# A change to a kernel

A Trainium2 kernel in Tile for eight cores. Each change is traced through the code before it is run; then its result is given, and at the end why.

## The inputs

From the reference program:

~~~python
kernel_name = 'mk_audio_tower_d1_tok_audfeat1024_r4_6f4d16'
~~~

The reference program's inputs, by name, type and shape, before any split over the cores:

~~~text
x: bfloat16 [8, 750, 256]
L0_tok_conv_w: bfloat16 [256, 256, 2]
L0_tok_conv_b: bfloat16 [256]
L0_tok_ln_gamma: bfloat16 [256]
L0_tok_ln_beta: bfloat16 [256]
L0_attn_Wq: bfloat16 [1024, 256]
L0_attn_Wk: bfloat16 [256, 256]
L0_attn_Wv: bfloat16 [256, 256]
L0_attn_Wo: bfloat16 [256, 1024]
L0_ffn_wg1: bfloat16 [256, 64]
L0_ffn_bg1: bfloat16 [64]
L0_ffn_wg2: bfloat16 [64, 8]
L0_ffn_w_in: bfloat16 [8, 256, 512]
L0_ffn_w_out: bfloat16 [8, 512, 256]
~~~

## The kernel

This version passes the check below. Lines that stand in the diff are not repeated here, as marked.

~~~python
import concourse.bass as bass
from concourse import mybir
F32 = mybir.dt.float32
BF16 = mybir.dt.bfloat16
F16 = mybir.dt.float16
ACT = mybir.ActivationFunctionType
ALU = mybir.AluOpType
AX = mybir.AxisListType
NT = 3
L = 750
S = 375
D = 256
# ... lines 13 to 18 stand in the diff
    nc = tc.nc
    pe, dve, act, pool, sp = nc.tensor, nc.vector, nc.scalar, nc.gpsimd, nc.sync
    out = outs[0]
    with (
# ... lines 23 to 34 stand in the diff
        warm = ct([128, 512], BF16, "warm")
        x_sb = ct([128, NT, 512], BF16, "x_sb")
        cw_sb = ct([128, 2, 512], BF16, "cw_sb")
        cb0 = ct([128, D], BF16, "cb0")
        on0 = ct([128, 128], BF16, "on0")
        nhalf = ct([128, 1], F32, "nhalf")
        econ = ct([128, NE], F32, "econ")
        dve.memset(idb[:], 0.0)
        dve.memset(cb0[:], 0.0)
        dve.memset(warm[:], 0.0)
        dve.memset(idl[:], 0.0)
        dve.memset(x_sb[:, 2, :], 0.0)
        dve.memset(on0[:], 1.0)
# ... lines 48 to 54 stand in the diff
        gam = ct([128, D], BF16, "gam")
        bet = ct([128, D], BF16, "bet")
        with tc.manual_schedule(engines={mybir.EngineType.Pool}):
            def eye(t, v):
                pool.affine_select(out=t[:], in_=t[:], compare_op=ALU.not_equal, fill=v, base=0,
                                   pattern=[[-1, 128]], channel_multiplier=1)
            eye(idb, 1.0)
            eye(idl, 0.5)
            pool.dma_start(out=gam[:], in_=ins["L0_tok_ln_gamma"][:].partition_broadcast(128))
            pool.dma_start(out=bet[:], in_=ins["L0_tok_ln_beta"][:].partition_broadcast(128))
            eye(idh, 1.0)
        xv = ins["x"].rearrange("a (t k) c -> (a t) (k c)", k=2)
        wq_sb = ct([128, 8, D], BF16, "wq_sb")
        wk_sb = ct([128, 2, D], BF16, "wk_sb")
        wv_sb = ct([128, 2, D], BF16, "wv_sb")
        wo_sb = ct([128, 2, 1024], BF16, "wo_sb")
        wg1 = ct([128, 2, 64], BF16, "wg1")
        bg1b = ct([64, 1], BF16, "bg1b")
        wg2b = ct([64, NE], BF16, "wg2b")
        win = ct([128, NE, 2, 512], BF16, "win")
        wout = ct([128, NE, 4, D], BF16, "wout")
        with tc.manual_schedule(engines={mybir.EngineType.SP}):
            sp.dma_start(out=x_sb[:, 0, :], in_=xv[0:128])
            act.dma_start(out=cw_sb[:], in_=ins["L0_tok_conv_w"].rearrange("(h p) i k -> p h (i k)", p=128))
            sp.dma_start(out=cb0[0:1, :], in_=ins["L0_tok_conv_b"].rearrange("(a c) -> a c", a=1))
            sp.dma_start(out=x_sb[:, 1, :], in_=xv[128:256])
            sp.dma_start(out=x_sb[0:LAST, 2, :], in_=xv[256:S])
            sp.dma_start(out=wq_sb[:], in_=ins["L0_attn_Wq"].rearrange("(m p) c -> p m c", p=128))
            sp.dma_start(out=wk_sb[:], in_=ins["L0_attn_Wk"].rearrange("(h p) c -> p h c", p=128))
            sp.dma_start(out=wv_sb[:], in_=ins["L0_attn_Wv"].rearrange("(h p) c -> p h c", p=128))
            sp.dma_start(out=wo_sb[:], in_=ins["L0_attn_Wo"].rearrange("(h p) c -> p h c", p=128))
            sp.dma_start(out=wg1[:], in_=ins["L0_ffn_wg1"].rearrange("(k p) g -> p k g", p=128))
            sp.dma_start(out=bg1b[:], in_=ins["L0_ffn_bg1"].rearrange("(g o) -> g o", o=1))
            sp.dma_start(out=wg2b[:], in_=ins["L0_ffn_wg2"][:, :])
            for e in range(0, NE, 2):
                for ee in range(2):
                    sp.dma_start(out=win[:, e + ee], in_=ins["L0_ffn_w_in"][e + ee].rearrange("(k p) f -> p k f", p=128))
                for ee in range(2):
                    sp.dma_start(out=wout[:, e + ee], in_=ins["L0_ffn_w_out"][e + ee].rearrange("(f p) d -> p f d", p=128))
# ... lines 94 to 100 stand in the diff
        cwT = ct([128, 4, D], BF16, "cwT")
        cwv = cw_sb[:].rearrange("p h (i k) -> p h k i", k=2)
        xT = ct([128, NT, 4, 128], BF16, "xT")
        h_sb = ct([128, NT, D], F32, "h_sb")
        xnT = ct([128, NT, 2, 128], BF16, "xnT")
        def xpose_x(i, copy):
            transposes([x_sb[:, i, j * 128:(j + 1) * 128] for j in range(4)], xT[:, i], copy)
        def stat_a(src, name):
            st = wk.tile([128, 6], F32, name=name + "st")
            dve.bn_stats(out=st[:], in_=src)
            mv = wk.tile([128, 2], F32, name=name + "mv")
            dve.bn_aggr(out=mv[:], in_=st[:])
            ve = wk.tile([128, 1], F32, name=name + "v")
            dve.tensor_scalar(out=ve[:], in0=mv[:, 1:2], scalar1=EPS, scalar2=None, op0=ALU.add)
            r = wk.tile([128, 1], F32, name=name + "r")
            pool.tensor_tensor(out=r[:], in0=ve[:], in1=nhalf[:], op=ALU.pow)
            return mv, r
        def stat_n(mv, r, name):
            nmr = wk.tile([128, 1], F32, name=name + "m")
# ... lines 120 to 126 stand in the diff
        def conv_main(i, ps):
# ... lines 128 to 136 stand in the diff
        pool.memset(V[:, :, :, 64:65], 1.0)
# ... lines 138 to 163 stand in the diff
                act.copy(out=wqT[:, kc, xx * 512:(xx + 1) * 512].rearrange("c (j u d) -> c u j d", u=2, j=4),
                         in_=pt[:, xx * 4:(xx + 1) * 4, :].rearrange("c m o -> c (m o)").rearrange("c (u j d) -> c u j d", u=2, j=4))
# ... lines 166 to 190 stand in the diff
            warmup(1)
# ... lines 192 to 392 stand in the diff
~~~

## The check

Each version is built for the chip and then run in the instruction-level simulator with its race detector on. The run must end, and the outputs must be finite and agree with the reference within bounds. A version can fail by a data race, a semaphore race, a deadlock, NaN or inf, wrong values, a read of memory that it has not written, or a refusal by the build. The simulator fills memory that was never written with NaN and refuses most reads of bytes that still belong to an earlier tile. Tile gives a tile its slot at its first write; tiles of one tag take their slots in the order in which the code first writes them, while other ready work may be reordered; a deadlock over slots is found when the kernel is built. The race detector takes semaphore waits and drains, with what follows from them, as order. Queue order serves between TensorE's matmuls and transposes, except in the row-tile case below; on another engine it does not order a compute instruction's write after an earlier compute instruction's read, whatever the distance. It also counts as data races, when nothing orders them, two engines on one PSUM bank and 32-partition quadrant, reads included; two matmuls from different row tiles of one tiling mode into one bank and quadrant; and two Pool instructions in which different Q7 cores both read or both write the same 16 partitions, the cores being counted from each operand's start partition. A wait on an engine's compute instruction covers its earlier compute instructions. Most reads of SBUF or PSUM bytes last written under another tensor's name are refused, padding included.

## Change 1, to the kernel above

~~~diff
--- before.py
+++ after.py
@@ -13,6 +13,21 @@
 NE = 8
 EPS = 1e-5
 LAST = S - 2 * 128
+ORDER = """
+bn1 zg2 ag1 bgc:A ep1 Qc0b hz2 S0:0 wo1:0 Vc0 th0:A pw1 bn2 S1:1 nm1 ag2 xn1:A ep2 mk0 th1:A xnT1:1 xnc1 pw2 A0.0 Q1a:0 woc1:A mk1 A0.1 nm2
+K1:0 A0.2 Q1b:1 xn2:A Kc1 A0.3 V1:1 A1.0 Qc1b:A xnT2:1 A0.4 Vc1:A S5:1 A1.1 xnc2 T0:0 A1.2 th5:A Qc1a K2:0 V2:1 A1.3 Kc2:A S2:0 A1.4 mk5
+Vc2:A Q2a:1 ex0:A A5.0 T1:1 th2:A A5.1 PV0:01 ex1:A N0.0 S3:0 mk2 N0.1 T5:0 Qc2a:A A2.0 PV1:01 ex5:A S8:1 N1.0 A2.1 th8:A N1.1 T2:1 th3:A
+mk8 S7:1 PV5:0 ex2:A A8.0 mk3 S4:0 N5.0 oT0:0 A8.1 th4:A A3.0 PV2:1 T8:1 oc0:A mk4 N2.0 S9:0 A3.1 th9:A A4.0 T3:0 th7:A mk9 S6:0 N2.1 A4.1
+ex3:A W0:1 mk7 A9.0 th6:A A7.0 Q2b:1 ex8:A mk6 h0.0 T4:0 A9.1 Qc2b:A PV8:1 A6.0 ex4:A T9:1 N8.0 S10:0 A6.1 S11:1 ex9:A N8.1 T6:0 h0.1 N5.1
+th10:A PV3:1 h0.2 A7.1 PV9:0 ex6:A h0.3 S13:0 mk10 N9.0 N3.0 N9.1 T7:1 N3.1 th13:A hp0 PV4:0 A10.0 PV6:1 ex7:A S12:0 y0 mk13 A10.1 yT0:0
+th12:A N4.0 yc0 T10:1 N6.0 N4.1 th11:A mk12 G0.0:0 N6.1 A13.0 ex10:A mk11 A12.0 PV7:0 ge0.0:A r0:1 A13.1 oT1:0 A11.0 G0.2:1 A12.1 A11.1
+T12:1 oc1 ge0.2:A G0.3:0 N7.0 N7.1 rg0:A T13:0 ge0.3:A rl0:0 PV10:1 l0.0 G0.1:1 l0.1 N10.0 l0.2 N10.1 lp0 H0.0:0 ge0.1:A W1:1 ex12:A g0.0
+g0.1 g0.2 g0.3 ac0.0 ex13:A h1.0 T11:1 h1.1 PV12:0 ex11:A PV13:1 h1.2 N12.0 h1.3 N13.0 N12.1 hp1 N13.1 PV11:0 y1 H0.1:1 N11.0 N11.1 yT1:0
+oT2:1 ac0.1 H0.2:0 oc2:A yc1 r1:1 G1.0:0 ac0.2 rg1:A G1.3:1 ge1.0:A rl1:0 W2:1 l1.0 l1.1 ge1.3:A l1.2 lp1 G1.1:0 h2.0 h2.1 H1.0:0 h2.2
+ge1.1:A h2.3 g1.0 hp2 g1.1 g1.2 G1.2:1 y2 g1.3 ac1.0 yT2:0 H1.1:1 ge1.2:A yc2 r2:0 G2.0:0 ac1.1 rg2:A rl2:0 G2.1:1 ge2.0:A l2.0 l2.1 l2.2
+lp2 H1.2:1 ge2.1:A H2.0:0 ac1.2 G2.2:0 g2.0 g2.1 g2.2 g2.3 ac2.0 H2.1:1 ge2.2:A G2.3:1 ac2.1 H2.2:0 ge2.3:A H1.3:1 ac2.2 ac1.3 H2.3:0 H0.3:1
+ac2.3 ac0.3
+""".split()
 def input_shard_spec():
     return {"x": (("core_a", "core_b", "hbm"), None, None)}
 def kernel(tc, ins, outs):
@@ -23,12 +38,17 @@
         tc.tile_pool(name="const", bufs=1) as const,
         tc.tile_pool(name="wk", bufs=3) as wk,
         tc.tile_pool(name="att", bufs=4) as att,
-        tc.tile_pool(name="psS", bufs=2, space=bass.MemoryType.PSUM) as psS,
-        tc.tile_pool(name="psT", bufs=2, space=bass.MemoryType.PSUM) as psT,
-        tc.tile_pool(name="psM", bufs=2, space=bass.MemoryType.PSUM) as psM,
+        tc.tile_pool(name="ps", bufs=1, space=bass.MemoryType.PSUM) as psum,
     ):
         def ct(shape, dt, name):
             return const.tile(shape, dt, name=name)
+        turn = {"s": 0, "m": 0, "t": 0}
+        def bank(kind, slot=None, dt=None):
+            if slot is None:
+                slot = turn[kind]
+                turn[kind] = 1 - slot
+            shape, std = {"s": ([128, 2, 512], F32), "m": ([128, 512], F32), "t": ([128, 8, 128], BF16)}[kind]
+            return psum.tile(shape, dt or std, name="%s%d" % (kind, slot))
         idb = ct([128, 128], BF16, "idb")
         idl = ct([128, 128], BF16, "idl")
         idh = ct([128, 128], F16, "idh")
@@ -48,7 +68,7 @@
         dve.memset(nhalf[:], -0.5)
         dve.memset(idh[:], 0.0)
         dve.memset(econ[:], 2.718281828459045)
-        wps = psM.tile([128, 512], F32, name="m")
+        wps = bank("m")
         def warmup(n):
             for _ in range(n):
                 pe.matmul(wps[:], lhsT=warm[:, 0:128], rhs=warm[:], start=True, stop=True)
@@ -94,7 +114,7 @@
         bg1 = ct([64, 1], F32, "bg1")
         wg2 = ct([64, NE], F32, "wg2")
         def transposes(blocks, dst, copy, dt=BF16, ident=None):
-            pt = psT.tile([128, 8, 128], BF16, name="pt")
+            pt = bank("t")
             for k, b in enumerate(blocks):
                 pe.transpose(pt[:, k, :], b, idb[:])
             copy(out=dst, in_=pt[:, 0:len(blocks), :])
@@ -120,7 +140,7 @@
             dve.scalar_tensor_tensor(out=nmr[:], in0=mv[:, 0:1], scalar=-1.0, in1=r[:], op0=ALU.mult, op1=ALU.mult)
             return nmr
         def conv_pre(i):
-            ps = psM.tile([128, 512], F32, name="m")
+            ps = bank("m")
             for j in range(4):
                 pe.matmul(ps[:, (j % 2) * 128:(j % 2 + 1) * 128], lhsT=xT[:, i, j, :], rhs=idl[:], start=(j == 0), stop=False)
             return ps
@@ -128,9 +148,6 @@
             for j in range(4):
                 pe.matmul(ps[:, 0:D], lhsT=xT[:, i, j, :], rhs=cwT[:, j, :], start=False, stop=False)
             pe.matmul(ps[:, 0:D], lhsT=on0[:], rhs=cb0[:], start=False, stop=True)
-        def ln_apply(src, name, dst):
-            mv, r = stat_a(src, name)
-            dve.tensor_scalar(out=dst, in0=src, scalar1=mv[:, 0:1], scalar2=r[:], op0=ALU.subtract, op1=ALU.mult)
         QT = ct([128, NT, 8, 128], BF16, "QT")
         KT = ct([128, 2, NT, 128], BF16, "KT")
         V = ct([128, NT, 4, 65], BF16, "V")
@@ -138,26 +155,28 @@
         wqT = ct([128, 2, 1024], BF16, "wqT")
         wkvT = ct([128, 2, 512], BF16, "wkvT")
         woT = ct([128, 8, D], BF16, "woT")
-        def qkv(i, cq):
-            ps = psM.tile([128, 512], F32, name="m")
-            qs = psS.tile([128, 2, 512], F32, name="s")
-            qv = qs[:].rearrange("p x (j n) -> p x j n", j=4)
+        def qkv_k(i):
+            kp = bank("m")
             for xx in range(2):
                 for kc in range(2):
-                    pe.matmul(ps[:, xx * 128:(xx + 1) * 128], lhsT=wkvT[:, kc, xx * 128:(xx + 1) * 128], rhs=xnT[:, i, kc, :],
+                    pe.matmul(kp[:, xx * 128:(xx + 1) * 128], lhsT=wkvT[:, kc, xx * 128:(xx + 1) * 128], rhs=xnT[:, i, kc, :],
                               start=(kc == 0), stop=(kc == 1))
-            for m in range(8):
-                xx, j = divmod(m, 4)
+            dve.tensor_copy(out=KT[:, :, i, :], in_=kp[:, 0:256].rearrange("p (x n) -> p x n", x=2))
+        def qkv_q(i, xx):
+            qs = bank("s")
+            for j in range(4):
+                m = xx * 4 + j
                 for kc in range(2):
-                    pe.matmul(qs[:, xx, j * 128:(j + 1) * 128], lhsT=wqT[:, kc, m * 128:(m + 1) * 128], rhs=xnT[:, i, kc, :], start=(kc == 0), stop=(kc == 1))
+                    pe.matmul(qs[:, 0, j * 128:(j + 1) * 128], lhsT=wqT[:, kc, m * 128:(m + 1) * 128], rhs=xnT[:, i, kc, :],
+                              start=(kc == 0), stop=(kc == 1))
+            return qs
+        def qkv_v(i):
+            vp = bank("m")
             for kc in range(2):
-                pe.matmul(ps[:, 256:512], lhsT=xnT[:, i, kc, :], rhs=wkvT[:, kc, 256:512], start=(kc == 0), stop=(kc == 1))
-            dve.tensor_copy(out=KT[:, :, i, :], in_=ps[:, 0:256].rearrange("p (x n) -> p x n", x=2))
-            cq[0](out=QT[:, i, 0:4, :], in_=qv[:, 0])
-            dve.tensor_copy(out=V[:, i, :, 0:64], in_=ps[:, 256:512].rearrange("p (g d) -> p g d", g=4))
-            cq[1](out=QT[:, i, 4:8, :], in_=qv[:, 1])
+                pe.matmul(vp[:, 0:256], lhsT=xnT[:, i, kc, :], rhs=wkvT[:, kc, 256:512], start=(kc == 0), stop=(kc == 1))
+            return vp
         def wq_prep(kc):
-            pt = psT.tile([128, 8, 128], BF16, name="pt")
+            pt = bank("t")
             for m in range(8):
                 pe.transpose(pt[:, m, :], wq_sb[:, m, kc * 128:(kc + 1) * 128], idb[:])
             for xx in range(2):
@@ -166,25 +185,17 @@
         def wkv_prep():
             transposes([w[:, hh, kc * 128:(kc + 1) * 128] for kc in range(2) for w in (wk_sb, wv_sb) for hh in range(2)],
                        wkvT[:].rearrange("p k (m c) -> p (k m) c", m=4), act.copy)
-        def wo_prep():
-            for ch in range(2):
-                transposes([wo_sb[:, ch, m * 128:(m + 1) * 128] for m in range(8)],
-                           woT[:, :, ch * 128:(ch + 1) * 128], act.copy)
+        def wo_prep(ch):
+            transposes([wo_sb[:, ch, m * 128:(m + 1) * 128] for m in range(8)],
+                       woT[:, :, ch * 128:(ch + 1) * 128], act.copy)
         EV, EA, EP = dve.tensor_copy, act.copy, mybir.EngineType
         IDN = ACT.Identity
-        def ln_z(i, ps, mv, r):
-            nmr = stat_n(mv, r, "n0")
+        def ln_z(i, ps, nmr, r):
             z = wk.tile([128, D], F32, name="z")
             act.activation(out=z[:], in_=ps[:, 0:D], func=IDN, scale=r[:], bias=nmr[:])
             zg = wk.tile([128, D], F32, name="zg")
             pool.tensor_tensor(out=zg[:], in0=z[:], in1=gam[:], op=ALU.mult)
             pool.tensor_tensor(out=h_sb[:, i, :], in0=zg[:], in1=bet[:], op=ALU.add)
-        def front_z(i):
-            mv, r = stat_a(h_sb[:, i, :], "n1")
-            nmr = stat_n(mv, r, "n1")
-            xn = wk.tile([128, D], BF16, name="xn")
-            act.activation(out=xn[:], in_=h_sb[:, i, :], func=IDN, scale=r[:], bias=nmr[:])
-            transposes([xn[:, 0:128], xn[:, 128:256]], xnT[:, i], EV)
         with tc.manual_schedule(engines={EP.PE, EP.Activation, EP.DVE, EP.Pool}):
             warmup(4)
             xpose_x(0, EV)
@@ -192,201 +203,324 @@
             transposes([cwv[:, h, j // 2, (j % 2) * 128:(j % 2 + 1) * 128] for j in range(4) for h in range(2)],
                        cwT[:].rearrange("p j (h o) -> p (j h) o", h=2), EV)
             p0 = conv_pre(0)
-            xpose_x(1, EA)
+            xpose_x(1, EV)
+            xpose_x(2, EA)
             conv_main(0, p0)
-            wq_prep(0)
             p1 = conv_pre(1)
             conv_main(1, p1)
+            wq_prep(0)
             wq_prep(1)
-            xpose_x(2, EA)
             wkv_prep()
             mv0, r0 = stat_a(p0[:, 0:D], "n0")
             a0 = wk.tile([128, D], F32, name="a")
             dve.scalar_tensor_tensor(out=a0[:], in0=p0[:, 0:D], scalar=mv0[:, 0:1], in1=gam[:], op0=ALU.subtract, op1=ALU.mult)
             mv1, r1 = stat_a(p1[:, 0:D], "n0")
             dve.scalar_tensor_tensor(out=h_sb[:, 0, :], in0=a0[:], scalar=r0[:], in1=bet[:], op0=ALU.mult, op1=ALU.add)
-            mvx, rx = stat_a(h_sb[:, 0, :], "n1")
-            ln_z(1, p1, mv1, r1)
             p2 = conv_pre(2)
             conv_main(2, p2)
+            mvx, rx = stat_a(h_sb[:, 0, :], "n1")
+            nmr1 = stat_n(mv1, r1, "n0")
+            mv2, r2 = stat_a(p2[:, 0:D], "n0")
+            ln_z(1, p1, nmr1, r1)
+            wo_prep(0)
             xn0 = wk.tile([128, D], BF16, name="xn")
             dve.tensor_scalar(out=xn0[:], in0=h_sb[:, 0, :], scalar1=mvx[:, 0:1], scalar2=rx[:], op0=ALU.subtract, op1=ALU.mult)
+            nmr2 = stat_n(mv2, r2, "n0")
+            z2 = wk.tile([128, D], F32, name="z")
+            act.activation(out=z2[:], in_=p2[:, 0:D], func=IDN, scale=r2[:], bias=nmr2[:])
             transposes([xn0[:, 0:128], xn0[:, 128:256]], xnT[:, 0], EV)
-            qkv(0, (EA, EA))
-            mv2, r2 = stat_a(p2[:, 0:D], "n0")
-            ln_z(2, p2, mv2, r2)
+            qkv_k(0)
+            q0a = qkv_q(0, 0)
+            act.copy(out=QT[:, 0, 0:4, :], in_=q0a[:, 0].rearrange("p (j n) -> p j n", j=4))
+            q0b = qkv_q(0, 1)
+            v0 = qkv_v(0)
         SC = 1.0 / 8.0 / 30.0
         O_sb = [ct([128, 16, 64], BF16, "O%d" % i) for i in range(NT)]
         KA = KT[:].rearrange("p x t n -> p x (t n)")
         NJ = (4, 2, 1)
-        def stage_a(u):
-            i, xx, j0 = u
+        units = [(i, xx, j0) for i in range(NT) for xx in range(2) for j0 in range(0, 4, NJ[i])]
+        NU = len(units)
+        h2 = ct([128, NT, D], F32, "h2")
+        x2T = ct([128, NT, 2, 128], BF16, "x2T")
+        gates = ct([128, NT, NE], F32, "gates")
+        ob = [ct([128, D], BF16, "ob%d" % i) for i in range(NT)]
+        ev = [ct([128, 8, D], BF16, "ev%d" % i) for i in range(NT)]
+        tt = [ct([128, 2 * NJ[u[0]], (u[0] + 1) * 128], F16, "t%d" % n) for n, u in enumerate(units)]
+        T = {"Q0b": q0b, "V0": v0, "z2": z2}
+        ops = {}
+        def sm(shape, dt, name):
+            return wk.tile(shape, dt, name=name)
+        def copier(eng):
+            return act.copy if eng == "A" else dve.tensor_copy
+        def add(name, fn, *args):
+            ops[name] = lambda slot, eng: fn(name, slot, eng, *args)
+        def stat_ops(pre, names, src):
+            def f0(n, s, e):
+                T[pre + "st"] = sm([128, 6], F32, "st")
+                dve.bn_stats(out=T[pre + "st"][:], in_=src())
+            def f1(n, s, e):
+                T[pre + "mv"] = sm([128, 2], F32, "mv")
+                dve.bn_aggr(out=T[pre + "mv"][:], in_=T[pre + "st"][:])
+            def f2(n, s, e):
+                T[pre + "ve"] = sm([128, 1], F32, "ve")
+                dve.tensor_scalar(out=T[pre + "ve"][:], in0=T[pre + "mv"][:, 1:2], scalar1=EPS, scalar2=None, op0=ALU.add)
+            def f3(n, s, e):
+                T[pre + "r"] = sm([128, 1], F32, "rr")
+                pool.tensor_tensor(out=T[pre + "r"][:], in0=T[pre + "ve"][:], in1=nhalf[:], op=ALU.pow)
+            for n, f in zip(names, (f0, f1, f2, f3)):
+                add(n, f)
+        def f_zg2(n, s, e):
+            T["zg"] = sm([128, D], F32, "zg")
+            pool.tensor_tensor(out=T["zg"][:], in0=T["z2"][:], in1=gam[:], op=ALU.mult)
+        def f_hz2(n, s, e):
+            pool.tensor_tensor(out=h_sb[:, 2, :], in0=T["zg"][:], in1=bet[:], op=ALU.add)
+        add("zg2", f_zg2)
+        add("hz2", f_hz2)
+        def f_nm(n, s, e, i):
+            T[n] = sm([128, 1], F32, "nmr")
+            dve.scalar_tensor_tensor(out=T[n][:], in0=T["x%dmv" % i][:, 0:1], scalar=-1.0, in1=T["x%dr" % i][:], op0=ALU.mult, op1=ALU.mult)
+        def f_xn(n, s, e, i):
+            T[n] = sm([128, D], BF16, "xn")
+            act.activation(out=T[n][:], in_=h_sb[:, i, :], func=IDN, scale=T["x%dr" % i][:], bias=T["nm%d" % i][:])
+        def f_tr(n, s, e, blocks, ident, dt):
+            T[n] = bank("t", s, dt)
+            for k, b in enumerate(blocks()):
+                pe.transpose(T[n][:, k, :], b, ident[:])
+        def f_cp(n, s, e, src, dst, view):
+            copier(e)(out=dst(), in_=view(T[src]))
+        def halves(key):
+            return lambda: [T[key][:, 0:128], T[key][:, 128:256]]
+        def f_K(n, s, e, i):
+            T[n] = bank("m", s)
+            for xx in range(2):
+                for kc in range(2):
+                    pe.matmul(T[n][:, xx * 128:(xx + 1) * 128], lhsT=wkvT[:, kc, xx * 128:(xx + 1) * 128], rhs=xnT[:, i, kc, :],
+                              start=(kc == 0), stop=(kc == 1))
+        def f_Q(n, s, e, i, xx):
+            T[n] = bank("s", s)
+            for j in range(4):
+                m = xx * 4 + j
+                for kc in range(2):
+                    pe.matmul(T[n][:, 0, j * 128:(j + 1) * 128], lhsT=wqT[:, kc, m * 128:(m + 1) * 128], rhs=xnT[:, i, kc, :],
+                              start=(kc == 0), stop=(kc == 1))
+        def f_V(n, s, e, i):
+            T[n] = bank("m", s)
+            for kc in range(2):
+                pe.matmul(T[n][:, 0:256], lhsT=xnT[:, i, kc, :], rhs=wkvT[:, kc, 256:512], start=(kc == 0), stop=(kc == 1))
+        for i in range(NT):
+            if i:
+                stat_ops("x%d" % i, ["%s%d" % (k, i) for k in ("bn", "ag", "ep", "pw")], lambda i=i: h_sb[:, i, :])
+                add("nm%d" % i, f_nm, i)
+                add("xn%d" % i, f_xn, i)
+                add("xnT%d" % i, f_tr, halves("xn%d" % i), idb, BF16)
+                add("xnc%d" % i, f_cp, "xnT%d" % i, lambda i=i: xnT[:, i], lambda p: p[:, 0:2, :])
+                add("K%d" % i, f_K, i)
+                add("Kc%d" % i, f_cp, "K%d" % i, lambda i=i: KT[:, :, i, :], lambda p: p[:, 0:256].rearrange("p (x n) -> p x n", x=2))
+                add("Q%da" % i, f_Q, i, 0)
+                add("Q%db" % i, f_Q, i, 1)
+                add("Qc%da" % i, f_cp, "Q%da" % i, lambda i=i: QT[:, i, 0:4, :], lambda p: p[:, 0].rearrange("p (j n) -> p j n", j=4))
+                add("V%d" % i, f_V, i)
+            add("Qc%db" % i, f_cp, "Q%db" % i, lambda i=i: QT[:, i, 4:8, :], lambda p: p[:, 0].rearrange("p (j n) -> p j n", j=4))
+            add("Vc%d" % i, f_cp, "V%d" % i, lambda i=i: V[:, i, :, 0:64], lambda p: p[:, 0:256].rearrange("p (g d) -> p g d", g=4))
+        add("wo1", f_tr, lambda: [wo_sb[:, 1, m * 128:(m + 1) * 128] for m in range(8)], idb, BF16)
+        add("woc1", f_cp, "wo1", lambda: woT[:, :, 128:256], lambda p: p[:])
+        def f_bgc(n, s, e):
+            act.copy(out=bg1[:], in_=bg1b[:])
+            act.copy(out=wg2[:], in_=wg2b[:])
+        add("bgc", f_bgc)
+        def f_S(n, s, e, i, xx, j0):
             K = (i + 1) * 128
-            nj = NJ[i]
-            nh = 2 * nj
-            s = psS.tile([128, 2, 512], F32, name="s")
-            for jj in range(nj):
+            T[n] = bank("s", s)
+            for jj in range(NJ[i]):
                 for v in range(2):
-                    pe.matmul(s[:, v, jj * K:(jj + 1) * K], lhsT=QT[v * 64:(v + 1) * 64, i, xx * 4 + j0 + jj, :],
+                    pe.matmul(T[n][:, v, jj * K:(jj + 1) * K], lhsT=QT[v * 64:(v + 1) * 64, i, xx * 4 + j0 + jj, :],
                               rhs=KA[v * 64:(v + 1) * 64, xx, 0:K], start=True, stop=True)
-            t = att.tile([128, nh, K], F16, name="t%d" % i)
-            act.activation(out=t[:].rearrange("p (u j) k -> p u (j k)", u=2), in_=s[:, :, 0:nj * K], func=ACT.Tanh, scale=SC)
-            pool.affine_select(out=t[:, :, K - 128:K], in_=t[:, :, K - 128:K], compare_op=ALU.is_ge, fill=-100.0, base=0,
+        def f_th(n, s, e, k, i):
+            act.activation(out=tt[k][:].rearrange("p (u j) k -> p u (j k)", u=2), in_=T["S%d" % k][:, :, 0:NJ[i] * (i + 1) * 128],
+                           func=ACT.Tanh, scale=SC)
+        def f_mk(n, s, e, k, i):
+            K = (i + 1) * 128
+            nh = 2 * NJ[i]
+            pool.affine_select(out=tt[k][:, :, K - 128:K], in_=tt[k][:, :, K - 128:K], compare_op=ALU.is_ge, fill=-100.0, base=0,
                                pattern=[[0, nh], [-1, 128]], channel_multiplier=1)
             if i == 2:
-                pool.affine_select(out=t[:, :, 0:128], in_=t[:, :, 0:128], compare_op=ALU.is_gt, fill=-100.0, base=0,
+                pool.affine_select(out=tt[k][:, :, 0:128], in_=tt[k][:, :, 0:128], compare_op=ALU.is_gt, fill=-100.0, base=0,
                                    pattern=[[0, nh], [1, 128]], channel_multiplier=-1)
-            mx = att.tile([128, nh], F32, name="mx%d" % i)
-            if i == 2:
-                f1 = att.tile([128, nh, K], F16, name="f1%d" % i)
-                for hh in range(nh):
-                    dve.tensor_scalar(out=f1[:, hh, :], in0=t[:, hh, :], scalar1=0.0, scalar2=-1000.0, op0=ALU.add, op1=ALU.max,
-                                      accum_out=mx[:, hh:hh + 1])
-            else:
-                f1 = att.tile([128, nh, K // 2], F16, name="f1%d" % i)
-                dve.tensor_tensor(out=f1[:], in0=t[:, :, 0:K // 2], in1=t[:, :, K // 2:K], op=ALU.max)
-                f2 = att.tile([128, nh, K // 4], F16, name="f2%d" % i)
-                dve.tensor_tensor(out=f2[:], in0=f1[:, :, 0:K // 4], in1=f1[:, :, K // 4:K // 2], op=ALU.max)
-                dve.tensor_reduce(out=mx[:], in_=f2[:], axis=AX.X, op=ALU.max)
+        def f_fold1(n, s, e, k):
+            T["f1", k] = att.tile([128, 8, 64], F16, name="fa")
+            dve.tensor_tensor(out=T["f1", k][:], in0=tt[k][:, :, 0:64], in1=tt[k][:, :, 64:128], op=ALU.max)
+        def f_fold2(n, s, e, k):
+            T["f2", k] = att.tile([128, 8, 32], F16, name="fb")
+            dve.tensor_tensor(out=T["f2", k][:], in0=T["f1", k][:, :, 0:32], in1=T["f1", k][:, :, 32:64], op=ALU.max)
+        def f_red(n, s, e, k):
+            T["mx", k] = att.tile([128, 8], F16, name="mxa")
+            dve.tensor_reduce(out=T["mx", k][:], in_=T["f2", k][:], axis=AX.X, op=ALU.max)
+        def f_dup(n, s, e, k):
+            T["m2", k] = att.tile([128, 8, 2], F16, name="m2a")
+            dve.tensor_copy(out=T["m2", k][:], in_=T["mx", k][:].unsqueeze(2).to_broadcast([128, 8, 2]))
+        def f_sub0(n, s, e, k):
+            tv = tt[k][:].rearrange("p h (a b) -> p h a b", b=2)
+            dve.tensor_tensor(out=tv, in0=tv, in1=T["m2", k][:].unsqueeze(2).to_broadcast([128, 8, 64, 2]), op=ALU.subtract)
+        def f_max(n, s, e, k, i):
+            nh = 2 * NJ[i]
+            T["mx", k] = att.tile([128, nh], F32, name="mx%d" % i)
+            junk = att.tile([128, nh, (i + 1) * 128], F16, name="jk%d" % i)
             for hh in range(nh):
-                dve.tensor_scalar(out=t[:, hh, :], in0=t[:, hh, :], scalar1=mx[:, hh:hh + 1], scalar2=None, op0=ALU.subtract)
-            return (t,)
-        def stage_b(u, t):
-            i, xx, j0 = u
-            K = (i + 1) * 128
-            nj = NJ[i]
-            nh = 2 * nj
-            nb = i + 1
-            pt = psT.tile([128, 8, 128], F16, name="pt")
-            for hh in range(nh):
-                for b in range(nb):
-                    pe.transpose(pt[:, hh * nb + b, :], t[:, hh, b * 128:(b + 1) * 128], idh[:])
-            pT = att.tile([128, 8, 128], F16, name="pT")
-            act.activation(out=pT[:, 0:nh * nb, :], in_=pt[:, 0:nh * nb, :], func=ACT.Exp, scale=30.0)
-            og = O_sb[i][:].rearrange("p (x u j) d -> p x u j d", x=2, u=2)
-            for v0, nv in (((0, 1), (1, 1)) if i == 0 else ((0, 2),)):
-                o = psM.tile([128, 512], F32, name="m")
-                n = nv * nj
-                ov = o[:, 0:n * 65].rearrange("p (h d) -> p h d", h=n)
-                for q in range(n):
+                dve.tensor_scalar(out=junk[:, hh, :], in0=tt[k][:, hh, :], scalar1=0.0, scalar2=-1000.0, op0=ALU.add, op1=ALU.max,
+                                  accum_out=T["mx", k][:, hh:hh + 1])
+        def f_sub(n, s, e, k, i):
+            for hh in range(2 * NJ[i]):
+                dve.tensor_scalar(out=tt[k][:, hh, :], in0=tt[k][:, hh, :], scalar1=T["mx", k][:, hh:hh + 1], scalar2=None, op0=ALU.subtract)
+        def f_ex(n, s, e, k, i):
+            nblk = 2 * NJ[i] * (i + 1)
+            T["pT", k] = ct([128, nblk, 128], F16, "pT%d" % k)
+            act.activation(out=T["pT", k][:], in_=T["T%d" % k][:, 0:nblk, :], func=ACT.Exp, scale=30.0)
+        def parts(i):
+            return ((0, 1), (1, 1)) if i == 0 else ((0, 2),)
+        def f_PV(n, s, e, k, i, xx):
+            nj, nb = NJ[i], i + 1
+            T[n] = []
+            for sl, (v0, nv) in zip(s, parts(i)):
+                o = bank("m", sl)
+                cnt = nv * nj
+                ov = o[:, 0:cnt * 65].rearrange("p (h d) -> p h d", h=cnt)
+                for q in range(cnt):
                     hh = v0 * nj + q
                     for b in range(nb):
-                        pe.matmul(ov[:, q, :], lhsT=pT[:, hh * nb + b, :], rhs=V[:, b, 2 * xx + hh // nj, :],
+                        pe.matmul(ov[:, q, :], lhsT=T["pT", k][:, hh * nb + b, :], rhs=V[:, b, 2 * xx + hh // nj, :],
                                   start=(b == 0), stop=(b == nb - 1))
-                rc = att.tile([128, n, 1], F32, name="rc%d" % i)
+                T[n].append((v0, nv, cnt, ov))
+        def f_rc(n, s, e, k, i):
+            T["rc", k] = []
+            for v0, nv, cnt, ov in T["PV%d" % k]:
+                rc = att.tile([128, cnt, 1], F32, name="rc%d_%d" % (i, v0))
                 dve.reciprocal(out=rc[:], in_=ov[:, :, 64:65])
+                T["rc", k].append(rc)
+        def f_nrm(n, s, e, k, i, xx, j0):
+            nj = NJ[i]
+            og = O_sb[i][:].rearrange("p (x u j) d -> p x u j d", x=2, u=2)
+            for (v0, nv, cnt, ov), rc in zip(T["PV%d" % k], T["rc", k]):
                 dve.tensor_tensor(out=og[:, xx, v0:v0 + nv, j0:j0 + nj, :],
                                   in0=ov[:, :, 0:64].rearrange("p (u j) d -> p u j d", u=nv),
                                   in1=rc[:].rearrange("p (u j) o -> p u j o", u=nv).to_broadcast([128, nv, nj, 64]), op=ALU.mult)
-        h2 = ct([128, NT, D], F32, "h2")
-        x2T = ct([128, NT, 2, 128], BF16, "x2T")
-        gates = ct([128, NT, NE], F32, "gates")
-        def project(i):
+        for k, (i, xx, j0) in enumerate(units):
+            add("S%d" % k, f_S, i, xx, j0)
+            add("th%d" % k, f_th, k, i)
+            add("mk%d" % k, f_mk, k, i)
+            if i == 0:
+                for q, f in enumerate((f_fold1, f_fold2, f_red, f_dup, f_sub0)):
+                    add("A%d.%d" % (k, q), f, k)
+            else:
+                add("A%d.0" % k, f_max, k, i)
+                add("A%d.1" % k, f_sub, k, i)
+            add("T%d" % k, f_tr, lambda k=k, i=i: [tt[k][:, hh, b * 128:(b + 1) * 128] for hh in range(2 * NJ[i]) for b in range(i + 1)], idh, F16)
+            add("ex%d" % k, f_ex, k, i)
+            add("PV%d" % k, f_PV, k, i, xx)
+            add("N%d.0" % k, f_rc, k, i)
+            add("N%d.1" % k, f_nrm, k, i, xx, j0)
+        def f_W(n, s, e, i):
+            T[n] = bank("m", s)
+            for m in range(8):
+                pe.matmul(T[n][:, 0:D], lhsT=T["oTs%d" % i][:, m, :], rhs=woT[:, m, :], start=(m == 0), stop=(m == 7))
+        def f_oc(n, s, e, i):
+            T["oTs%d" % i] = ct([128, 8, 128], BF16, "oTs%d" % i)
+            copier(e)(out=T["oTs%d" % i][:], in_=T["oT%d" % i][:])
+        def f_h(n, s, e, i):
+            dve.tensor_tensor(out=h2[:, i, :], in0=T["W%d" % i][:, 0:D], in1=h_sb[:, i, :], op=ALU.add)
+        def f_y(n, s, e, i):
+            T[n] = sm([128, D], BF16, "xn2")
+            dve.tensor_scalar(out=T[n][:], in0=h2[:, i, :], scalar1=T["h%dmv" % i][:, 0:1], scalar2=T["h%dr" % i][:],
+                              op0=ALU.subtract, op1=ALU.mult)
+        def f_r(n, s, e, i):
+            T[n] = bank("m", s)
+            for kc in range(2):
+                pe.matmul(T[n][0:64, 0:128], lhsT=wg1[:, kc, :], rhs=x2T[:, i, kc, :], start=(kc == 0), stop=(kc == 1))
+        def f_rg(n, s, e, i):
+            T[n] = sm([64, 128], F32, "gT")
+            act.activation(out=T[n][:], in_=T["r%d" % i][0:64, 0:128], func=ACT.Gelu, bias=bg1[:], scale=1.0)
+        def f_rl(n, s, e, i):
+            T[n] = bank("m", s)
+            pe.matmul(T[n][:, 0:NE], lhsT=T["rg%d" % i][:], rhs=wg2[:], start=True, stop=True)
+        def f_l0(n, s, e, i):
+            T["lg", i] = sm([128, NE], F32, "lg")
+            dve.tensor_copy(out=T["lg", i][:], in_=T["rl%d" % i][:, 0:NE])
+        def f_l1(n, s, e, i):
+            T["m8", i] = sm([128, 8], F32, "m8")
+            dve.max(out=T["m8", i][:], in_=T["lg", i][:])
+        def f_l2(n, s, e, i):
+            T["dl", i] = sm([128, NE], F32, "dl")
+            dve.tensor_scalar(out=T["dl", i][:], in0=T["lg", i][:], scalar1=T["m8", i][:, 0:1], scalar2=None, op0=ALU.subtract)
+        def f_lp(n, s, e, i):
+            T["ex8", i] = sm([128, NE], F32, "ex8")
+            pool.tensor_tensor(out=T["ex8", i][:], in0=econ[:], in1=T["dl", i][:], op=ALU.pow)
+        def f_g0(n, s, e, i):
+            T["sm", i] = sm([128, 1], F32, "sm")
+            dve.tensor_reduce(out=T["sm", i][:], in_=T["ex8", i][:], axis=AX.X, op=ALU.add)
+        def f_g1(n, s, e, i):
+            T["rs", i] = sm([128, 1], F32, "rs")
+            dve.reciprocal(out=T["rs", i][:], in_=T["sm", i][:])
+        def f_g2(n, s, e, i):
+            T["sel", i] = sm([128, NE], F32, "sel")
+            dve.tensor_scalar(out=T["sel", i][:], in0=T["lg", i][:], scalar1=T["m8", i][:, 1:2], scalar2=T["rs", i][:],
+                              op0=ALU.is_ge, op1=ALU.mult)
+        def f_g3(n, s, e, i):
+            dve.tensor_tensor(out=gates[:, i, :], in0=T["ex8", i][:], in1=T["sel", i][:], op=ALU.mult)
+        def f_G(n, s, e, i, p):
+            T[n] = bank("s", s)
+            for ee in range(2):
+                for f in range(4):
+                    for kc in range(2):
+                        pe.matmul(T[n][:, ee, f * 128:(f + 1) * 128], lhsT=win[:, 2 * p + ee, kc, f * 128:(f + 1) * 128],
+                                  rhs=x2T[:, i, kc, :], start=(kc == 0), stop=(kc == 1))
+        def f_ge(n, s, e, i, p):
+            T[n] = att.tile([128, 2, 4, 128], BF16, name="hT")
+            act.activation(out=T[n][:].rearrange("p e f n -> p e (f n)"), in_=T["G%d.%d" % (i, p)][:], func=ACT.Gelu)
+        def f_H(n, s, e, i, p):
+            T[n] = bank("m", s)
+            for ee in range(2):
+                for f in range(4):
+                    pe.matmul(T[n][:, ee * D:(ee + 1) * D], lhsT=T["ge%d.%d" % (i, p)][:, ee, f, :], rhs=wout[:, 2 * p + ee, f, :],
+                              start=(f == 0), stop=(f == 3))
+        accs = {}
+        seen = {i: 0 for i in range(NT)}
+        def f_ac(n, s, e, i, p):
+            for ee in range(2):
+                seen[i] += 1
+                acc = accs.get(i, h2[:, i, :])
+                dst = ob[i][:] if seen[i] == NE else sm([128, D], F32, "acc")[:]
+                x = 2 * p + ee
+                dve.scalar_tensor_tensor(out=dst, in0=T["H%d.%d" % (i, p)][:, ee * D:(ee + 1) * D], scalar=gates[:, i, x:x + 1],
+                                         in1=acc, op0=ALU.mult, op1=ALU.add)
+                accs[i] = dst
+            if seen[i] == NE:
+                send(i)
+        for i in range(NT):
             of = O_sb[i][:].rearrange("p h d -> p (h d)")
-            oT = wk.tile([128, 8, 128], BF16, name="oT")
-            transposes([of[:, m * 128:(m + 1) * 128] for m in range(8)], oT[:], dve.tensor_copy)
-            ps = psM.tile([128, 512], F32, name="m")
-            for m in range(8):
-                pe.matmul(ps[:, 0:D], lhsT=oT[:, m, :], rhs=woT[:, m, :], start=(m == 0), stop=(m == 7))
-            dve.tensor_tensor(out=h2[:, i, :], in0=ps[:, 0:D], in1=h_sb[:, i, :], op=ALU.add)
-            xn2 = wk.tile([128, D], BF16, name="xn2")
-            ln_apply(h2[:, i, :], "n2", xn2[:])
-            transposes([xn2[:, 0:128], xn2[:, 128:256]], x2T[:, i], dve.tensor_copy)
-        def route(i):
-            ps = psM.tile([128, 512], F32, name="m")
-            for kc in range(2):
-                pe.matmul(ps[0:64, 0:128], lhsT=wg1[:, kc, :], rhs=x2T[:, i, kc, :], start=(kc == 0), stop=(kc == 1))
-            gT = wk.tile([64, 128], F32, name="gT")
-            act.activation(out=gT[:], in_=ps[0:64, 0:128], func=ACT.Gelu, bias=bg1[:], scale=1.0)
-            lp = psM.tile([128, 512], F32, name="m")
-            pe.matmul(lp[:, 0:NE], lhsT=gT[:], rhs=wg2[:], start=True, stop=True)
-            lg = wk.tile([128, NE], F32, name="lg")
-            dve.tensor_copy(out=lg[:], in_=lp[:, 0:NE])
-            mx = wk.tile([128, 8], F32, name="mx8")
-            dve.max(out=mx[:], in_=lg[:])
-            dl = wk.tile([128, NE], F32, name="dl")
-            dve.tensor_scalar(out=dl[:], in0=lg[:], scalar1=mx[:, 0:1], scalar2=None, op0=ALU.subtract)
-            ex = wk.tile([128, NE], F32, name="ex")
-            pool.tensor_tensor(out=ex[:], in0=econ[:], in1=dl[:], op=ALU.pow)
-            sm = wk.tile([128, 1], F32, name="sm")
-            dve.tensor_reduce(out=sm[:], in_=ex[:], axis=AX.X, op=ALU.add)
-            rs = wk.tile([128, 1], F32, name="rs")
-            dve.reciprocal(out=rs[:], in_=sm[:])
-            sel = wk.tile([128, NE], F32, name="sel")
-            dve.tensor_scalar(out=sel[:], in0=lg[:], scalar1=mx[:, 1:2], scalar2=rs[:], op0=ALU.is_ge, op1=ALU.mult)
-            dve.tensor_tensor(out=gates[:, i, :], in0=ex[:], in1=sel[:], op=ALU.mult)
-        ob = [ct([128, D], BF16, "ob%d" % i) for i in range(NT)]
-        def moe(i):
-            acc = h2[:, i, :]
-            for e0 in range(0, NE, 2):
-                hp = psS.tile([128, 2, 512], F32, name="s")
-                for ee in range(2):
-                    for f in range(4):
-                        for kc in range(2):
-                            pe.matmul(hp[:, ee, f * 128:(f + 1) * 128], lhsT=win[:, e0 + ee, kc, f * 128:(f + 1) * 128],
-                                      rhs=x2T[:, i, kc, :], start=(kc == 0), stop=(kc == 1))
-                hT = att.tile([128, 2, 4, 128], BF16, name="hT")
-                act.activation(out=hT[:].rearrange("p e f n -> p e (f n)"), in_=hp[:], func=ACT.Gelu)
-                op = psM.tile([128, 512], F32, name="m")
-                for ee in range(2):
-                    for f in range(4):
-                        pe.matmul(op[:, ee * D:(ee + 1) * D], lhsT=hT[:, ee, f, :], rhs=wout[:, e0 + ee, f, :],
-                                  start=(f == 0), stop=(f == 3))
-                for ee in range(2):
-                    e = e0 + ee
-                    if e == NE - 1:
-                        dst = ob[i][:]
-                    else:
-                        nacc = wk.tile([128, D], F32, name="acc")
-                        dst = nacc[:]
-                    dve.scalar_tensor_tensor(out=dst, in0=op[:, ee * D:(ee + 1) * D], scalar=gates[:, i, e:e + 1],
-                                             in1=acc, op0=ALU.mult, op1=ALU.add)
-                    acc = dst
-        ev = [ct([128, 8, D], BF16, "ev%d" % i) for i in range(NT)]
-        def send(cc, i):
-            inc = cc.remote_dma_broadcast_einops(ev[i][:], ob[i][:], remote_sem=cc.sems[i], repeat="R p f -> S p R f")
-            cc.wait_inc(cc.sems[i], inc, acquire=[ev[i][:]])
-            n = 128 if i < 2 else LAST
-            sp.dma_start(out=out[:, i * 128:i * 128 + n, :].rearrange("r p f -> p r f"), in_=ev[i][0:n])
-        units = {i: [(i, xx, j0) for xx in range(2) for j0 in range(0, 4, NJ[i])] for i in range(NT)}
-        pend = []
-        def drain(depth):
-            while len(pend) > depth:
-                v, st = pend.pop(0)
-                stage_b(v, *st)
-        def push(us, depth=3):
-            for u in us:
-                pend.append((u, stage_a(u)))
-                drain(depth)
+            add("oT%d" % i, f_tr, lambda of=of: [of[:, m * 128:(m + 1) * 128] for m in range(8)], idb, BF16)
+            add("oc%d" % i, f_oc, i)
+            add("W%d" % i, f_W, i)
+            add("h%d.0" % i, f_h, i)
+            stat_ops("h%d" % i, ["h%d.1" % i, "h%d.2" % i, "h%d.3" % i, "hp%d" % i], lambda i=i: h2[:, i, :])
+            add("y%d" % i, f_y, i)
+            add("yT%d" % i, f_tr, halves("y%d" % i), idb, BF16)
+            add("yc%d" % i, f_cp, "yT%d" % i, lambda i=i: x2T[:, i], lambda p: p[:, 0:2, :])
+            for n, f in (("r%d", f_r), ("rg%d", f_rg), ("rl%d", f_rl), ("l%d.0", f_l0), ("l%d.1", f_l1), ("l%d.2", f_l2), ("lp%d", f_lp),
+                         ("g%d.0", f_g0), ("g%d.1", f_g1), ("g%d.2", f_g2), ("g%d.3", f_g3)):
+                add(n % i, f, i)
+            for p in range(4):
+                for c, f in (("G", f_G), ("ge", f_ge), ("H", f_H), ("ac", f_ac)):
+                    add("%s%d.%d" % (c, i, p), f, i, p)
         with (
-            tc.manual_schedule(engines={EP.Activation}),
-            tc.collective(replica_groups=[list(range(8))], shared_outs=[e[:] for e in ev], sems=NT) as cc,
+            tc.manual_schedule(engines={EP.PE, EP.Activation, EP.DVE, EP.Pool}),
+            tc.collective(replica_groups=[list(range(8))], shared_outs=[v[:] for v in ev], sems=NT) as cc,
         ):
-            push(units[0][:1])
-            front_z(1)
-            push(units[0][1:])
-            front_z(2)
-            qkv(1, (EA, EA))
-            push(units[1][:1])
-            wo_prep()
-            push(units[1][1:2])
-            qkv(2, (EA, EA))
-            push(units[1][2:])
-            push(units[2][:2])
-            project(0)
-            push(units[2][2:5])
-            project(1)
-            push(units[2][5:])
-            drain(0)
-            project(2)
-            act.copy(out=bg1[:], in_=bg1b[:])
-            act.copy(out=wg2[:], in_=wg2b[:])
-            route(0)
-            moe(0)
-            send(cc, 0)
-            route(1)
-            moe(1)
-            send(cc, 1)
-            route(2)
-            moe(2)
-            send(cc, 2)
+            def send(i):
+                inc = cc.remote_dma_broadcast_einops(ev[i][:], ob[i][:], remote_sem=cc.sems[i], repeat="R p f -> S p R f")
+                cc.wait_inc(cc.sems[i], inc, acquire=[ev[i][:]])
+                n = 128 if i < 2 else LAST
+                sp.dma_start(out=out[:, i * 128:i * 128 + n, :].rearrange("r p f -> p r f"), in_=ev[i][0:n])
+            for item in ORDER:
+                name, _, rest = item.partition(":")
+                slots = [int(ch) for ch in rest if ch.isdigit()]
+                eng = "A" if "A" in rest else "D"
+                ops[name](slots if name.startswith("PV") else (slots[0] if slots else None), eng)
~~~

### Trace

1. Inventory in diff order.
   - ORDER: a fixed list of operation names, slots and "A" marks.
   - Pools: psS, psT and psM become one pool with bufs=1 and tags s0, s1, m0, m1, t0, t1. wk stays at bufs=3 and att at bufs=4.
   - wps, transposes, conv_pre, wq_prep: tiles now come from `bank`.
   - ln_apply and front_z are removed; qkv is split into qkv_k, qkv_q, qkv_v.
   - Preamble: reordered; it leaves q0b, v0 and z2 for ORDER.
   - Main part: closures that fill `ops`; new const tiles tt, pT, oTs; wk tags st, mv, ve, rr, nmr, acc; att tags fa, fb, mxa, m2a, jk, hT.
   - End: PE, ACT, DVE and Pool run under `manual_schedule`, and ORDER is executed.

2. PSUM size. s tiles are 2×512×4 = 4096 bytes, two banks each; m is 2048 and t is 8×128×2 = 2048. The total is 4 + 2 + 2 = 8 banks, all of PSUM. The F16 form of t has the same size.

3. Preamble turns. wps takes m0, p0 m1, p1 m0, p2 m1, kp m0, vp m1. p2 is first written after `a0`, the last reader of p0. kp is written after `ln_z(1, p1, ...)`, and vp after z2's activation and the bn_stats of p2. t alternates, each with its copy inside `transposes` or wq_prep. q0a takes s0 and is copied; q0b takes s1 and is left to Qc0b, while v0 in m1 is left to Vc0.

4. s slots in ORDER: does any new writer precede the last reader of the old tile? s0 goes S0/th0, Q1a/Qc1a, S2/th2, S3/th3, S4/th4, S9/th9, S6/th6, S10/th10, S13/th13, S12/th12, G0.0/ge0.0, G0.3/ge0.3, G1.0/ge1.0, G1.1/ge1.1, G2.0/ge2.0, G2.2/ge2.2. s1 goes Qc0b, S1/th1, Q1b/Qc1b, S5/th5, Q2a/Qc2a, S8/th8, S7/th7, Q2b/Qc2b, S11/th11, G0.2/ge0.2, G0.1/ge0.1, G1.3/ge1.3, G1.2/ge1.2, G2.1/ge2.1, G2.3/ge2.3. Each reader stands before the next writer.

5. m slots, first, middle and last trips. K1:0 follows the KT copy; V1:1 follows Vc0. PV0:01 follows Kc2 and Vc2. PV5:0 holds m0 until N5.1, and the next m0 writer is PV9:0, after N5.1. W0:1 follows N2.1, PV8:1 follows h0.0. Late: H1.2:1 after ac1.1, H2.0:0 after l2.0, H2.1:1 after ac1.2, H2.2:0 after ac2.0, H1.3:1 after ac2.1, H2.3:0 after ac2.2, H0.3:1 after ac1.3. No cycle is found there.

6. t slots. wo1:0/woc1, T0/ex0, T5/ex5, oT0/oc0, T3/ex3, T4/ex4, T6/ex6, yT0/yc0, oT1/oc1 on t0; xnT1/xnc1, xnT2/xnc2, T1/ex1, T2/ex2, T8/ex8, T9/ex9, T7/ex7, T10/ex10, T12/ex12, T11/ex11, oT2/oc2 on t1. These alternate properly.

7. Producers before consumers. S5 needs QT columns 4..7 and K of block 1: Qc1b and Kc1 precede it. S10 needs Qc2b, which stands before it. oT1 needs N2.1 to N5.1, all earlier. T13 follows A13.1, and mk13 precedes A13.0. W0 needs woc1, done early.

8. Row tiles: S writes v=0 and v=1 from rows 0 and 64, into `T[n][:, v, ...]`, so into two different banks. No clash of row tiles in a bank.

9. New operands. `f_sub0` views tt as [128, 8, 64, 2] against a broadcast of m2, in SBUF on DVE. `f_red` writes a max, not a sum, to F16. The PSUM operands of f_nrm, f_h and f_ac are one tensor input each. Pool touches SBUF only. tt and pT add 24576 bytes each, oTs 6144.

10. hT, tag of 4 buffers. ge0.3 is held until H0.3, nearly the last item. Live counts: 0.0, 0.2, 0.3, then H0.0, then 0.1 gives 3; after H0.1 and H0.2 only 0.3; then 1.0 and 1.3 give 3; after H1.0, 1.1 gives 3; after H1.1, 1.2 gives 3, and 2.0 gives 4 (0.3, 1.3, 1.2, 2.0). H1.2 precedes ge2.1, which gives 4 again. With slots taken from a free pool this just fits.

11. acc: the same question, with 3 buffers. The line is `dst = ob[i][:] if seen[i] == NE else sm([128, D], F32, "acc")[:]`; all three i share tag "acc" in wk. Each ac op makes two tiles, and the second instruction reads the first tile through `in1=acc`. The order of the ac items is ac0.0, ac0.1, ac0.2, ac1.0, ac1.1, ac1.2, ac2.0, ac2.1, ac2.2, ac1.3, ac2.3, ac0.3.

12. Run by hand. ac0.0 to ac0.2 write a1..a6; a6 stays live, since its reader is the first instruction of ac0.3. ac1.0 writes b1 and b2: a6, b1, b2 are 3 slots, and b1 frees after b2. ac1.1 and ac1.2 go on to b6, at most 3 at a time. Left live: a6 and b6, whose reader is the first of ac1.3.

13. ac2.0, first instruction: in1 is h2, dst c1, so a6, b6, c1 fill all 3 slots. Second instruction: reads c1, writes c2, which needs a fourth slot. c1 frees only after this very instruction; b6 frees at ac1.3 and a6 at ac0.3, both later.

14. Can DVE run ac1.3 or ac0.3 first? `tc.manual_schedule(engines={EP.PE, EP.Activation, EP.DVE, EP.Pool})` fixes DVE's order to the code's, and every ac is on DVE. Nor does `ob` relieve it: it is chosen only at seen 8. The old moe(i) ran one chain at a time and needed two slots, so the interleaving is what exceeds three.

15. Other wk tags: st, mv, ve, rr, nmr have short lives. x1 and x2 statistics are used before the h ones; three slots suffice. lg, m8, ex8 have one tile per i, three in all.

16. Weighing: the PSUM slots and hT close; acc does not. The wait for c2's slot is a cycle on every schedule and does not depend on data, so it should be found while the kernel is built, ahead of any race or value fault. The forecast is a deadlock over slots of tag "acc".

Verdict before the run: it deadlocks (chance of passing: 4 in 100).

### Result

The version deadlocked.

~~~text
concourse.bass_interp.DeadlockException: Deadlock detected!
Tile acc_1536 (needed by I-1537, InstTensorScalarPtr from kernel.py::492) is waiting for a slot of tag 'acc' (without tag= or offset=, a tile's tag is its name) of pool 'wk' (bufs=3); all of that tag's slots are held by acc_1305, acc_1508, acc_1534.
Tile m0_1570 (needed by I-1571, InstMatmult from kernel.py::482) is waiting for a slot of tag 'm0' (without tag= or offset=, a tile's tag is its name) of pool 'ps' (bufs=1); all of that tag's slots are held by m0_1497.
If the tiles on a line above must be live at the same time, raise bufs= for their tag or give some of them another tag.
Core 0, ins I-1567, InstTensorScalarPtr from kernel.py::492 deadlocked waiting for instruction I-1537, InstTensorScalarPtr from kernel.py::492 to complete in instruction I-1567
Core 0, ins I-1569, InstTensorScalarPtr from kernel.py::492 deadlocked waiting for instruction I-1567, InstTensorScalarPtr from kernel.py::492 to complete in instruction I-1569
Core 0, ins I-1572, InstMatmult from kernel.py::482 deadlocked waiting for instruction I-1571, InstMatmult from kernel.py::482 to start in instruction I-1572
Core 0, ins I-1573, InstMatmult from kernel.py::482 deadlocked waiting for instruction I-1572, InstMatmult from kernel.py::482 to start in instruction I-1573
Core 0, ins I-1577, InstMatmult from kernel.py::482 deadlocked waiting for instruction I-1
~~~

## Trying a fix

Steps 11 to 14 found it: acc_1305 and acc_1508 are the parked sums of chains 0 and 1, acc_1534 is the first sum of ac2.0, and acc_1536 is its second. m0_1570, the tile of H2.2, waits behind H2.0's m0_1497, which ac2.0 still has to read. Running sums need storage per chain, which h2 already gives.

~~~diff
--- before.py
+++ after.py
@@ -482,15 +482,13 @@
                     pe.matmul(T[n][:, ee * D:(ee + 1) * D], lhsT=T["ge%d.%d" % (i, p)][:, ee, f, :], rhs=wout[:, 2 * p + ee, f, :],
                               start=(f == 0), stop=(f == 3))
-        accs = {}
         seen = {i: 0 for i in range(NT)}
         def f_ac(n, s, e, i, p):
             for ee in range(2):
                 seen[i] += 1
-                acc = accs.get(i, h2[:, i, :])
-                dst = ob[i][:] if seen[i] == NE else sm([128, D], F32, "acc")[:]
+                acc = h2[:, i, :]
+                dst = ob[i][:] if seen[i] == NE else acc
                 x = 2 * p + ee
                 dve.scalar_tensor_tensor(out=dst, in0=T["H%d.%d" % (i, p)][:, ee * D:(ee + 1) * D], scalar=gates[:, i, x:x + 1],
                                          in1=acc, op0=ALU.mult, op1=ALU.add)
-                accs[i] = dst
             if seen[i] == NE:
                 send(i)
~~~

Tag acc disappears, so no chain waits for a slot and 3072 bytes per partition are freed. Each sum but a chain's last overwrites the F32 slice of h2 that it reads, element for element. The statistics and y of each i, the other readers of h2, stand before its first ac. A recount of hT peaks at 4, and the m slots close. The remaining risk is a race or wrong value that the deadlock hid in the rewritten schedule. Chance of passing: 84 in 100.

The patched version passed the check.

The run confirms that the `acc` cycle is gone and that no second fault showed in the check; the patched version was not run on a chip. The patch cures the fault: summing into `h2[:, i, :]` needs no slot. It gives up separate tiles for the sums and the residual value in `h2`, which no later item reads otherwise. A tag per chain, `"acc%d" % i`, would also end the cycle, if its slots fit in SBUF.

## Why change 1 failed

The rule, from how Tile gives slots to a tag: a tag must have at least as many slots as tiles that must live together, here four against three. Tiles of one tag are first written in the code's order, so the later items that would free the parked tiles cannot go ahead of the blocked write.

In the kernel before the change, `moe(i)` ran each chain to `ob[i]` before the next, so two slots sufficed.

On a chip. The build stops while the instructions are being ordered, so no program exists and nothing reaches a chip.

The trace in hindsight. The forecast was right. Steps 12 and 13 decided it, and they hold. Step 11 gives the right order, but its "Each ac op makes two tiles" is false for `ac1.3`, `ac2.3` and `ac0.3`: each makes one, since its second sum goes to `ob[i]`. Step 1 lists `acc` and `hT` with the new tiles, but the old `moe` already used both tags. Step 6 is incomplete: its t0 list omits `T13:0`, `yT1:0` and `yT2:0`. Each is copied out before the next t0 writer, so its conclusion stands. Step 7 names more than `S5` reads: unit 5 is (1, 1, 2), so it reads QT indices 6 and 7, which `Qc1b` writes among 4 to 7. Step 14 leaned on `manual_schedule` keeping order; the order of first writes within tag `acc` already keeps `ac1.3` and `ac0.3` behind the blocked write. Step 10's four live `hT` tiles recount correctly, and the patched version, which leaves that tag at four buffers, passed.

To carry over. When a fixed schedule interleaves accumulation chains that earlier ran one after another, count per tag the parked tile of every other open chain, plus the old and new tile of the chain being advanced, against bufs.
